# A change to a kernel

A Trainium2 kernel in raw Bass. Each change is traced through the code before it is run; then its result is given, and at the end why.

## The inputs

From the reference program:

~~~python
kernel_name = 'mk_macaron_d4_jaxref_r8_46a4c3'
~~~

The reference program's inputs, by name, type and shape:

~~~text
L0_attn_x: float32 [2, 1024, 128]
L0_attn_log_A: float32 [128]
L0_attn_B_w: float32 [128, 128]
L0_attn_B_b: float32 [128]
L0_attn_C_w: float32 [128, 128]
L0_attn_C_b: float32 [128]
L0_ffn_cn_w1: float32 [128, 128]
L0_ffn_cn_b1: float32 [128]
L0_ffn_cn_w2: float32 [128, 64]
L0_ffn_cn_b2: float32 [64]
L0_ffn_cn_w3: float32 [64, 32]
L0_ffn_cn_b3: float32 [32]
L0_ffn_cn_w4: float32 [32, 1]
L0_ffn_cn_b4: float32 [1]
L0_ffn_gc_w1: float32 [128, 64]
L0_ffn_gc_b1: float32 [64]
L0_ffn_gc_w2: float32 [64, 32]
L0_ffn_gc_b2: float32 [32]
L0_ffn_gc_w3: float32 [32, 1]
L0_ffn_gc_b3: float32 [1]
L0_ffn_adaptive_range: float32 [1]
L1_attn_Wq: float32 [128, 128]
L1_attn_bq: float32 [128]
L1_attn_Wk: float32 [128, 128]
L1_attn_bk: float32 [128]
L1_attn_Wv: float32 [128, 128]
L1_attn_bv: float32 [128]
L1_attn_Wo: float32 [128, 128]
L1_attn_bo: float32 [128]
L1_ffn_router_w: float32 [128, 8]
L1_ffn_up_w: float32 [7, 128, 512]
L1_ffn_gate_w: float32 [7, 128, 512]
L1_ffn_down_w: float32 [7, 512, 128]
L1_ffn_shared_up_w: float32 [128, 512]
L1_ffn_shared_gate_w: float32 [128, 512]
L1_ffn_shared_down_w: float32 [512, 128]
L2_attn_norm_w: float32 [128]
L2_attn_norm_b: float32 [128]
L2_attn_qkv_w: float32 [384, 128]
L2_attn_qkv_b: float32 [384]
L2_attn_proj_w: float32 [128, 128]
L2_attn_proj_b: float32 [128]
L2_ffn_w1_w: float32 [512, 128]
L2_ffn_w1_s: float32 [512]
L2_ffn_w2_w: float32 [512, 128]
L2_ffn_w2_s: float32 [512]
L2_ffn_h1_w: float32 [512, 512]
L2_ffn_h1_s: float32 [512]
L2_ffn_h2_w: float32 [512, 512]
L2_ffn_h2_s: float32 [512]
L2_ffn_w3_w: float32 [128, 512]
L2_ffn_w3_s: float32 [128]
L3_attn_norm1_w: float32 [128]
L3_attn_norm2_w: float32 [128]
L3_attn_g_wq: float32 [128, 128]
L3_attn_g_kv_down: float32 [128, 32]
L3_attn_g_k_up: float32 [32, 32]
L3_attn_g_v_up: float32 [32, 32]
L3_attn_g_wo: float32 [128, 128]
L3_attn_l_wq: float32 [128, 128]
L3_attn_l_wk: float32 [128, 32]
L3_attn_l_wv: float32 [128, 32]
L3_attn_l_wo: float32 [128, 128]
L3_ffn_Wg: float32 [128, 32]
L3_ffn_W1: float32 [32, 128, 64]
L3_ffn_W2: float32 [32, 64, 128]
L3_ffn_W3: float32 [32, 128, 64]
L3_ffn_Ws1: float32 [128, 128]
L3_ffn_Ws2: float32 [128, 128]
L3_ffn_Ws3: float32 [128, 128]
~~~

## The kernel

This version passes the check below. Parts that the changes do not touch are left out, as marked.

~~~python
from contextlib import ExitStack
import numpy as np
import concourse.bass as bass
from concourse import mybir
ALU = mybir.AluOpType
ACT = mybir.ActivationFunctionType
AX = mybir.AxisListType
F32 = mybir.dt.float32
BF16 = mybir.dt.bfloat16
U16 = mybir.dt.uint16
I32 = mybir.dt.int32
P = 128
D = 128
NB, T = 2, 1024
N = NB * T
NT = N // P
CH = 512
NC = N // CH
TPC = CH // P
LN_EPS = 1e-5
def columns(widths):
    at, out = 0, {}
# ... lines 23 to 36 left out
L3_COLS, L3_W = columns([
    ("router", 32), ("g_q", 128), ("g_qr", 128), ("g_down", 32), ("g_k", 32), ("g_krv", 64), ("g_o", 128), ("l_qkv", 352), ("l_o", 128),
    ("gcos", 64), ("gsin", 64), ("lcos", 64), ("lsin", 64), ("norm1", 1), ("norm2", 1)])
# ... lines 40 to 43 left out
    def __init__(self, eng, sem):
        self.eng, self.sem, self.n = eng, sem, 0
# ... lines 46 to 51 left out
    def chain(self, ins):
        self.after(self.did(ins))
class Core:
    def __init__(self, nc, ctx):
        self.nc, self.ctx = nc, ctx
        self.stage_sems = []
        self.x = self.sb(ctx, "x", [P, NT, D])
        self.xn_row = self.sb(ctx, "xn_row", [P, NT, ROW])
        self.xn = self.xn_row[:, :, 0:D]
        self.xnT = self.sb(ctx, "xnT", [P, N])
        self.stats = self.sb(ctx, "stats", [P, NT, 6])
        self.meanvar = self.sb(ctx, "meanvar", [P, NT, 2])
        self.rstd = self.sb(ctx, "rstd", [P, NT])
        self.zero = self.sb(ctx, "zero", [P, 8 * ROW])
        self.spare = self.sb(ctx, "spare", [P, NT + 8])
        self.mhalf = self.sb(ctx, "mhalf", [P, NT])
        self.const = self.sb(ctx, "const", [P, CONST_W])
        self.psum = ctx.enter_context(nc.psum_tensor("psum", [P, 8, CH], F32))
    def sb(self, ctx, name, shape, dt=F32):
        return ctx.enter_context(self.nc.sbuf_tensor(name, shape, dt))
# ... lines 72 to 75 left out
    def sem(self, ctx, name):
        s = self.nc.alloc_semaphore(name, num=self.first_stage_sem + len(self.stage_sems))
        self.stage_sems.append(s)
        return s
    def block(self, ctx):
        sems, self.stage_sems = self.stage_sems, []
# ... lines 82 to 87 left out
    def c(self, name):
        a, w = CONST_COLS[name]
        return self.const[:, a:a + w]
class LayerNorm:
    BANKS = (6, 7)
    def __init__(self, core, ctx, tag, x_in=None, banks=BANKS, ahead=0):
        self.k = core
        self.banks = banks
        self.ahead = ahead
        self.x_in = x_in
        self.var_ready = core.sem(ctx, tag + "var_ready")
        self.eps_added = core.sem(ctx, tag + "eps_added")
        self.rstd_ready = core.sem(ctx, tag + "rstd_ready")
        self.stat_step = core.sem(ctx, tag + "stat_step")
        self.xn_ready = core.sem(ctx, tag + "xn_ready")
        self.turned = core.sem(ctx, tag + "turned")
        self.xnT_ready = core.sem(ctx, tag + "xnT_ready")
    def statistics(self, v, c):
        k = self.k
        tiles = range(TPC * c, TPC * (c + 1))
# ... lines 108 to 121 left out
    def vector(self, v):
        self.statistics(v, self.ahead)
        for c in range(self.ahead, NC):
            if c + 1 < NC:
                self.statistics(v, c + 1)
            self.normalise(v, c)
# ... lines 128 to 144 left out
    def scalar(self, act, c):
        k = self.k
        act.wait_ge(self.turned, c + 1)
        act.activation(k.xnT[:, c * CH:(c + 1) * CH], k.psum[:, self.banks[c % 2], :], ACT.Copy).then_inc(self.xnT_ready, 1)
class Ahead:
    def __init__(self, core, ctx, tag, src, dst, behind=None):
        self.k, self.src, self.dst, self.behind = core, src, dst, behind
        self.stat_step = core.sem(ctx, tag + "stat_step")
        self.var_ready = core.sem(ctx, tag + "var_ready")
        self.eps_added = core.sem(ctx, tag + "eps_added")
        self.rstd_ready = core.sem(ctx, tag + "rstd_ready")
        self.xn_ready = core.sem(ctx, tag + "xn_ready")
    def statistics(self, v, c):
        k = self.k
        tiles = range(TPC * c, TPC * (c + 1))
# ... lines 160 to 182 left out
        rows = dram["x"][c * CH:(c + 1) * CH, :].rearrange("(t p) d -> p t d", p=P)
# ... lines 184 to 187 left out
    tile, name, sem = loads[0]
# ... lines 189 to 192 left out
    for tile, name, sem in loads[1:]:
# ... lines 194 to 196 left out
        for rows in (sorted_x[call], routed_y[call][0:sorted_x[call].shape[0], :]):
# ... lines 198 to 200 left out
def coupling_stage(core, w0, w0_in, tag, loading=None):
# ... lines 202 to 205 left out
    def w(name, rows=P):
        a, n = L0_COLS[name]
        return w0[0:rows, a:a + n]
    with ExitStack() as ctx:
        ln = LayerNorm(core, ctx, tag, core.x_in if loading else None)
# ... lines 211 to 221 left out
        slope = core.sb(ctx, tag + "slope", [P, 2])
# ... lines 223 to 270 left out
                s.chain(v.tensor_reduce(behind[:, :], core.c("earlier"), AX.X, ALU.add))
# ... lines 272 to 363 left out
    def w(name, rows=P):
        a, n = L0_COLS[name]
        return w0[0:rows, a:a + n]
    with ExitStack() as ctx:
        ln = LayerNorm(core, ctx, tag)
# ... lines 369 to 425 left out
def top1_stage(core, ahead, w1, w1_in, dram_experts, sorted_x, routed_y, cleared, scattered, returned, call, tag):
# ... lines 427 to 430 left out
    BLOCKS = (N + (E - 1) * (P - 1)) // P
# ... lines 432 to 439 left out
        ln = LayerNorm(core, ctx, tag, ahead=ahead)
# ... lines 441 to 455 left out
        table = core.sb(ctx, tag + "table", [P, BLOCKS], I32)
        experts = core.sb(ctx, tag + "experts", [P, E - 1, 3 * H])
        shared = core.sb(ctx, tag + "shared", [P, 3 * H])
        rows = core.sb(ctx, tag + "rows", [P, BLOCKS, ROW])
# ... lines 460 to 476 left out
        table_ready = core.sem(ctx, tag + "table_ready")
# ... lines 478 to 485 left out
        up_pe = core.sem(ctx, tag + "up_pe")
# ... lines 487 to 492 left out
        down_pe = core.sem(ctx, tag + "down_pe")
# ... lines 494 to 622 left out
            def down(k, e):
                pe.wait_ge(hidT_ready, k + 1)
                pe.wait_ge(out_read, k + NC - 1)
                for j in range(HT):
                    ins = pe.matmul(core.psum[:, DOWN[k % 2], 0:D], block_hidT[:, k % 2, j * P:(j + 1) * P], weights(e, DOWN_AT + j * P, D),
                                    start=(j == 0), stop=(j == HT - 1))
                ins.then_inc(down_pe, 1)
# ... lines 630 to 760 left out
    def w(name, j=0):
        a, n = L2_COLS[name]
        return w2[:, a + j * P:a + (j + 1) * P] if n > HT else w2[:, a + j:a + j + 1]
    with ExitStack() as ctx:
        ln = LayerNorm(core, ctx, tag, ahead=ahead)
# ... lines 766 to 771 left out
        up_pe = core.sem(ctx, tag + "up_pe")
# ... lines 773 to 868 left out
class Norm:
    BANKS = (6, 7)
    def __init__(self, core, ctx, tag, src, dst, rms=False, eps=LN_EPS, ahead=0, grow=None):
        self.ahead, self.grow = ahead, grow
        self.k, self.src, self.dst, self.rms, self.eps = core, src, dst, rms, eps
        self.square = core.sb(ctx, tag + "square", [P, NT])
        self.stat_step = core.sem(ctx, tag + "stat_step")
        self.var_ready = core.sem(ctx, tag + "var_ready")
        self.pool_step = core.sem(ctx, tag + "pool_step")
        self.rstd_ready = core.sem(ctx, tag + "rstd_ready")
        self.xn_ready = core.sem(ctx, tag + "xn_ready")
        self.turned = core.sem(ctx, tag + "turned")
        self.xnT_ready = core.sem(ctx, tag + "xnT_ready")
    def statistics(self, v, c):
        k = self.k
        tiles = range(TPC * c, TPC * (c + 1))
# ... lines 885 to 900 left out
    def vector(self, v):
        self.statistics(v, self.ahead)
        for c in range(self.ahead, NC):
            if c + 1 < NC:
                self.statistics(v, c + 1)
            self.normalise(v, c)
    def pool(self, g):
        k = self.k
        s = Steps(g, self.pool_step)
        for c in range(self.ahead, NC):
            a, b = TPC * c, TPC * (c + 1)
            g.wait_ge(self.var_ready, b - TPC * self.ahead)
            var, mean, r = k.meanvar[:, a:b, 1], k.meanvar[:, a:b, 0], k.rstd[:, a:b]
# ... lines 914 to 922 left out
    def tensor(self, pe, c):
        k = self.k
        if c >= 2:
            pe.wait_ge(self.xnT_ready, c - 1)
        for t in range(TPC):
            if c >= self.ahead:
                pe.wait_ge(self.xn_ready, TPC * (c - self.ahead) + t + 1)
            ins = pe.transpose(k.psum[:, self.BANKS[c % 2], t * P:(t + 1) * P], self.dst[:, TPC * c + t, :], k.c("ident"))
        ins.then_inc(self.turned, 1)
    def scalar(self, act, c, gain=1.0, bias=0.0):
        k = self.k
        act.wait_ge(self.turned, c + 1)
        act.activation(k.xnT[:, c * CH:(c + 1) * CH], k.psum[:, self.BANKS[c % 2], :], ACT.Identity, bias=bias, scale=gain).then_inc(self.xnT_ready, 1)
# ... lines 936 to 943 stand in the diff
        self.ks = core.sb(ctx, tag + "ks", [P, ring] + key_shape, BF16)
    @staticmethod
    def semaphores(core, tag, ring):
        spilled = [[core.weight_sem(core.ctx, f"{tag}spilled{i}{odd}") for odd in range(2)] for i in range(2)]
        return spilled, [core.weight_sem(core.ctx, f"{tag}stack_in{s}") for s in range(ring)]
    def blank(self, sp, zero, blanked):
        unused = slice(self.PARTS ** 2 * HD, P)
        k = self.ks[unused, :, :, :].rearrange("r s h t -> r (s h t)") if len(self.ks.shape) == 4 else self.ks[unused, :, :].rearrange("r s t -> r (s t)")
        for rows in (self.qs[unused, :, :, :, :].rearrange("r s f h t -> r (s f h t)"), k):
# ... lines 953 to 961 stand in the diff
        b, g = divmod(n, GPB)
        for half in range(HALVES):
            q = self.scratch[0][b, half, g, :, :, :].rearrange("i (d h) t -> (i d) (h t)", h=GROUP)
            sp.dma_start(self.qs[0:parts * parts * HD, slot, half, :, :].rearrange("r h t -> r (h t)"),
                         q.unsqueeze(1).broadcast_to([parts * HD, parts, GROUP * CH])).then_inc(sem, 16)
        k = self.scratch[1].rearrange("p b (g d h) t -> d p (b g) (h t)", d=HD, h=GROUP)
        for i in range(parts):
            rows = slice(i * parts * HD, (i + 1) * parts * HD)
            if self.scratch[1].shape[2] == P:
                sp.dma_start(self.ks[rows, slot, :, :].rearrange("r h t -> r (h t)"), k[:, :, n, :]).then_inc(sem, 16)
            else:
                sp.dma_start(self.ks[rows, slot, :], k[:, :, b, g * T:(g + 1) * T]).then_inc(sem, 16)
class Split:
# ... lines 975 to 1027 stand in the diff
        for c in range(half):
            self.sync(sp, c)
        self.stacks.landed(sp, half)
        self.stacks.load(sp, 0)
# ... lines 1032 to 1037 left out
HEADS, HD = 16, 8
GROUP = 4
def rope_project_stage(core, w3, w3_in, v_all, stacks, tag):
    nc = core.nc
    TILES = T // P
    Q, K = range(2)
    def w(name, rows=P):
        a, n = L1_COLS[name]
        return w3[0:rows, a:a + n]
    with ExitStack() as ctx:
        ln = LayerNorm(core, ctx, tag)
        sp_ = Split(core, ctx, tag, (P, P), stacks)
        wide = core.sb(ctx, tag + "wide", [P, 2, TILES, P])
        table = core.sb(ctx, tag + "table", [P, 2, T])
        bias = core.sb(ctx, tag + "bias", [P, 4])
        cosed = core.sb(ctx, tag + "cosed", [P, 2, CH])
        sined = core.sb(ctx, tag + "sined", [P, 2, CH])
        heads = core.sb(ctx, tag + "heads", [P, 2, 2, CH])
        wide_ready = core.sem(ctx, tag + "wide_ready")
        table_pe = core.sem(ctx, tag + "table_pe")
        table_ready = core.sem(ctx, tag + "table_ready")
# ... lines 1059 to 1061 left out
        v_ready = core.sem(ctx, tag + "v_ready")
# ... lines 1063 to 1074 left out
        def _(pe):
# ... lines 1076 to 1086 left out
            for c in range(NC):
# ... lines 1088 to 1094 left out
                if c >= 2:
                    pe.wait_ge(v_ready, c - 1)
# ... lines 1097 to 1099 left out
        def sources(c):
            return [heads[:, c % 2, i, :] for i in range(2)]
        @block.scalar
        def _(act):
            act.wait_ge(w3_in, 16)
            for f, name in enumerate(("cos", "sin")):
                for g in range(GROUP):
                    dst = wide[:, f, :, g * GROUP * HD:(g + 1) * GROUP * HD].rearrange("p k (d h) -> p k d h", h=GROUP)
                    src = w(name).rearrange("p (k d) -> p k d", d=HD).unsqueeze(3).broadcast_to([P, TILES, HD, GROUP])
                    act.activation(dst, src, ACT.Copy).then_inc(wide_ready, 1)
            ln.scalar(act, 0)
            act.wait_ge(table_pe, 1)
            act.activation(table[:, :, :].rearrange("p f t -> p (f t)"), core.psum[:, 0:4, :].rearrange("p b t -> p (b t)"), ACT.Copy).then_inc(table_ready, 1)
            act.activation(bias[:, :], core.psum[:, BIAS_BANK, :].rearrange("p (i q) -> p i q", q=P)[:, :, 0], ACT.Copy).then_inc(table_ready, 1)
            for c in range(1, NC):
                ln.scalar(act, c)
            for c in range(NC + 1):
# ... lines 1117 to 1120 left out
                if c < NC:
                    for i in range(2):
                        sp_.scalar_part(act, c, 0, i, sources(c)[i])
        @block.vector
        def _(v):
            v.wait_ge(w3_in, 16)
            ln.vector(v)
            v.wait_ge(table_ready, 2)
            def turn(c, n):
# ... lines 1130 to 1144 stand in the diff
                src = core.psum[:, V_BANK[c % 2], :].rearrange("p (t d) -> p t d", d=D)
                v.tensor_tensor(dst, src, w("v_b").unsqueeze(1).broadcast_to([P, TPC, D]), ALU.add).then_inc(v_ready, 1)
            def rest(c, p, i):
                if c >= 0:
                    sp_.vector_part(v, c, p, i, sources(c)[i])
# ... lines 1150 to 1169 left out
GPB = HEADS // GROUP
GROUPS = NB * GPB
HALVES = T // CH
KPH = KT // HALVES
def causal_blocks():
    out = []
    for half in range(HALVES):
        for kt in range(KPH * (half + 1)):
            at = max(half * CH, kt * P)
# ... lines 1179 to 1184 left out
def attend_guarded_stage(core, masks, masks_in, v_all, stacks, ones, w_out, w_out_in, b_out, out, tag, norms):
    nc = core.nc
    PARTS = Split.PARTS
    GUARDS = Stacks.GUARDS
    ROWS = GUARDS.start
    G = GROUP
# ... lines 1191 to 1194 left out
    SLOTS = 3
    MAX_BANK = (3, 4, 5)
    O_BANK = (6, 7)
    CHAIN = G * KPH
    blocks = causal_blocks()
    BLOCKS = len(blocks)
    units = []
    first_unit = []
    for b, (half, kt, at, wide, diagonal) in enumerate(blocks):
# ... lines 1204 to 1238 left out
    ahead = []
# ... lines 1240 to 1255 left out
        left = core.sb(ctx, tag + "left", [CHAIN, HALVES, P])
        rest = core.sb(ctx, tag + "rest", [CHAIN, 2, P])
# ... lines 1258 to 1432 left out
            def project(c, bank):
                pe.wait_ge(oT_ready, c + 1)
                for t in range(TPC):
                    ins = pe.matmul(core.psum[:, bank, t * P:(t + 1) * P], core.xnT[:, c * CH + t * P:c * CH + (t + 1) * P], w_out, start=True, stop=True)
                ins.then_inc(y_pe, 1)
# ... lines 1438 to 1561 left out
def attend_causal_stage(core, masks, masks_in, v_all, stacks, w_out, w_out_in, out, tag):
    nc = core.nc
    PARTS = Split.PARTS
    ROWS = PARTS ** 2 * HD
    G = GROUP
# ... lines 1567 to 1570 left out
    SLOTS = 3
    O_BANK = (6, 7)
    blocks = causal_blocks()
    BLOCKS = len(blocks)
    units = []
    first_unit = []
    for b, (half, kt, at, wide, diagonal) in enumerate(blocks):
# ... lines 1578 to 1686 left out
            def project(c, bank):
                pe.wait_ge(oT_ready, c + 1)
                for t in range(TPC):
                    ins = pe.matmul(core.psum[:, bank, t * P:(t + 1) * P], core.xnT[:, c * CH + t * P:c * CH + (t + 1) * P], w_out, start=True, stop=True)
                ins.then_inc(y_pe, 1)
# ... lines 1692 to 1793 left out
    PARTS = Split.PARTS
# ... lines 1795 to 1802 left out
    WIDE = P + window
# ... lines 1804 to 1868 left out
            def values(n, kt):
                pe.wait_ge(masked, n * KT + kt + 1)
                if kt == 0:
                    pe.wait_ge(vslot_ready, n + 1)
                    if n:
                        pe.wait_ge(o_ready, 2 * n - 1)
                if kt == KPH - 1 and n:
                    pe.wait_ge(o_ready, 2 * n)
                lo, hi = kt * P, kt * P + width(kt)
                edge = min(hi, (kt // KPH + 1) * CH)
                for a, b in ((lo, edge), (edge, hi)):
                    if a == b:
                        continue
                    for hh in range(G):
                        ins = pe.matmul(core.psum[32 * hh:32 * hh + 32, O_BANK + a // CH, a % CH:a % CH + b - a], vslot[:, n % 2, kt, :],
                                        probs[:, (n * KT + kt) % PROBS, hh, a - lo:b - lo], start=a % CH == 0 and (kt == 0 or a > lo), stop=kt in (KPH - 1, KT - 1),
                                        tile_position=(0, 32 * hh), skip_group_check=True)
                ins.then_inc(pv_pe, 1)
# ... lines 1887 to 1986 left out
    def w(name, rows=P):
        a, n = L2A_COLS[name]
        return w4[0:rows, a:a + n]
    with ExitStack() as ctx:
        last = LayerNorm(core, ctx, tag + "x_", ahead=NC - 1)
        ln = Norm(core, ctx, tag, core.xn, xr, ahead=NC - 1)
# ... lines 1993 to 2001 left out
        v_ready = core.sem(ctx, tag + "v_ready")
# ... lines 2003 to 2112 left out
def top4_stage(core, ahead, w5, w5_in, dram_experts, dram_factor, tag):
    nc = core.nc
    E, TOP, CAPACITY = 32, 4, 4 * N * 4 // 32
    PAIRS = E // 2
# ... lines 2117 to 2121 left out
    SLOTS, FACTORS, PRODS, HIDS = 6, 3, LAG + 2, 2
# ... lines 2123 to 2129 left out
    with ExitStack() as ctx:
        ln = LayerNorm(core, ctx, tag, banks=(0, 1), ahead=ahead)
# ... lines 2132 to 2143 left out
        before = core.sb(ctx, tag + "before", [P, P])
        turned = core.sb(ctx, tag + "turned", [P, NC, P])
# ... lines 2146 to 2169 left out
        up_pe = core.sem(ctx, tag + "up_pe")
# ... lines 2171 to 2175 left out
        down_pe = core.sem(ctx, tag + "down_pe")
# ... lines 2177 to 2285 left out
            def down(n):
                c, pair = n % NC, pair_of(n)
                if pair < 0:
                    pe.wait_ge(early_ready, n + 1)
                    left, weights = prod[:, n % PRODS, :], shared[:, 2, :]
                else:
                    pe.wait_ge(hid_ready, n - NC + 1)
                    left, weights = hid[:, n % HIDS, :], slot[:, pair % SLOTS, 2, :]
                for t in range(TPC):
                    ins = pe.matmul(core.psum[:, c, t * P:(t + 1) * P], left[:, t * P:(t + 1) * P], weights,
                                    start=pair < 0 and t == 0, stop=False, skip_group_check=True)
                ins.then_inc(down_pe, 1)
# ... lines 2298 to 2330 left out
        def _(v):
            s = Steps(v, dve_step)
            v.tensor_tensor(before[:, :], core.c("earlier"), core.c("ones"), ALU.subtract).then_inc(before_set, 1)
# ... lines 2334 to 2366 left out
            def weigh(n):
                pair, c = pair_of(n), n % NC
# ... lines 2369 to 2373 left out
                v.tensor_tensor(hid[:, n % HIDS, :], prod[:, n % PRODS, :], spread[:, pair % FACTORS, c * CH:(c + 1) * CH], ALU.mult).then_inc(hid_ready, 1)
            def multiply(n):
                v.wait_ge(silu_ready, n + 1)
                v.wait_ge(up_pe, n + 1)
                if n - PRODS < NC:
                    v.wait_ge(down_pe, n - PRODS + 1)
# ... lines 2380 to 2390 left out
            for c in range(NC):
                v.wait_ge(down_pe, STEPS - NC + c + 1)
                xs = core.x[:, TPC * c:TPC * (c + 1), :].rearrange("p t d -> p (t d)")
                s.did(v.scalar_tensor_tensor(xs, core.psum[:, c, :], 0.5, xs, ALU.mult, ALU.add))
def gqa_project_stage(core, w5, w5_in, v_all, stacks, kind, tag):
    nc = core.nc
    EPS = 1e-6
    KV = 4
    QK = D + KV * HD
    VW = KV * HD
    LATENT = 32
    def w(name, rows=P):
        a, n = L3_COLS[name]
        return w5[0:rows, a:a + n]
    with ExitStack() as ctx:
        xr = core.sb(ctx, tag + "xr", [P, NT, D])
        if kind == "g":
            ln = Norm(core, ctx, tag, core.x, xr, eps=LN_EPS * EPS, grow=1.0 + EPS)
            rise = core.sb(ctx, tag + "rise", [P, NT])
            shift = core.sb(ctx, tag + "shift", [P, NT])
            rise_step = core.sem(ctx, tag + "rise_step")
# ... lines 2412 to 2442 stand in the diff
            if kind == "g":
                g.tensor_scalar(rise[:, :], core.meanvar[:, :, 1], LN_EPS, None, ALU.add).then_inc(rise_step, 1)
# ... lines 2445 to 2451 left out
        def _(sp):
            sp_.sync_all(sp)
# ... lines 2454 to 2503 stand in the diff
                    project(c + 2)
                turn(c)
        @block.scalar
# ... lines 2507 to 2542 stand in the diff
                if kind == "g":
                    act.wait_ge(rise_step, 4)
                    for t in range(TPC * c, TPC * (c + 1)):
                        act.activation(core.xn[:, t, :], core.x[:, t, :], ACT.Identity, bias=shift[:, t:t + 1], scale=rise[:, t:t + 1]).then_inc(row_made, 1)
            for p in range(Split.PARTS):
# ... lines 2548 to 2600 stand in the diff
                    rest(c - 1, 2)
            rest(NC - 1, 1)
            rest(NC - 1, 2)
# ... lines 2604 to 2614 left out
def build(nc, dram, dram_out):
    with ExitStack() as ctx:
        core = Core(nc, ctx)
# ... lines 2618 to 2622 left out
        w5 = core.sb(ctx, "w5", [P, L3_W])
        masks = core.sb(ctx, "masks", [P, MASK_W], BF16)
        w0_in, w1_in, w2_in, w3_in, w4_in, w5_in, masks_in = (
            core.weight_sem(ctx, f"{n}_in") for n in ("w0", "w1", "w2", "w3", "w4", "w5", "masks"))
# ... lines 2627 to 2630 left out
        scratch = [nc.dram_tensor("scratch_q", (NB, HALVES, GPB, Split.PARTS, GROUP * HD, CH), BF16, kind="Internal").ap(),
                   nc.dram_tensor("scratch_k", (Split.PARTS, NB, P, T), BF16, kind="Internal").ap()]
        scratch3 = [scratch[0], nc.dram_tensor("scratch_k3", (Split.PARTS, NB, 4 * HD, T), BF16, kind="Internal").ap()]
        sems = {tag: Stacks.semaphores(core, tag, ring) for tag, ring in (("a1_", 3), ("ga_", 3), ("la_", 4))}
# ... lines 2635 to 2640 left out
        BLOCKS = N // P + 6
# ... lines 2642 to 2644 left out
        core.x_in = [core.weight_sem(ctx, f"x_in{c}") for c in range(NC)]
        core.const_in = core.weight_sem(ctx, "const_in")
        core.zero_set = core.weight_sem(ctx, "zero_set")
        core.mhalf_set = core.weight_sem(ctx, "mhalf_set")
        core.numbered = core.weight_sem(ctx, "numbered")
# ... lines 2650 to 2652 left out
        scan_stage(core, w0, "s_")
        coupling_stage(core, w0, w0_in, "c2_")
# ... lines 2655 to 2661 stand in the diff
        with ExitStack() as xctx:
            xr = core.sb(xctx, "h_xr", [P, NT, D])
            def both(ctx):
                first = Ahead(core, ctx, "f1_n_", core.x, core.xn)
                return [first, Ahead(core, ctx, "f1_r_", core.xn, xr, first)]
            mlp_stage(core, w2, w2_in, "f1_", 0, both)
            channels_stage(core, w4, w4_in, xr, "h_", only("h_n_"))
        mlp_stage(core, w2, w2_in, "f2_", 1, only("f2_n_"))
        factors = nc.dram_tensor("factors", (32, N), F32, kind="Internal").ap()
        top4_stage(core, NC - 1, w5, w5_in, dram["experts3"], factors, "t1_")
        for kind in "gl":
# ... lines 2673 to 2679 stand in the diff
                else:
                    attend_band_stage(core, masks, masks_in, v_all, stacks, 32, w5_("l_o"), w5_in, core.x, core.xn, "la_")
        top4_stage(core, 0, w5, w5_in, dram["experts3"], factors, "t2_")
        store_stage(core, dram_out, loads)
def packed(cols, width, parts):
    out = np.zeros((P, width), np.float32)
    for name, a in parts.items():
        at, w = cols[name]
# ... lines 2688 to 2694 left out
def laid_out(i):
# ... lines 2696 to 2698 left out
    for dst, src, sign in ((0, 2, 1), (1, 3, -1), (2, 0, -1), (3, 1, 1)):
# ... lines 2700 to 2715 left out
    def hidden(w, shared):
        both = np.concatenate([w, shared[None]])
        return both.reshape(8, P, 4, P)
    down = np.concatenate([i["L1_ffn_down_w"], i["L1_ffn_shared_down_w"][None]]).reshape(8, 4, P, P).transpose(0, 2, 1, 3)
# ... lines 2720 to 2724 left out
    def rope_tables(base, interleaved):
# ... lines 2726 to 2728 left out
        cos, sin = np.cos(angle), np.sin(angle)
        if interleaved:
            both = [np.stack(z, axis=-1).reshape(T, HD) for z in ((cos, cos), (-sin, sin))]
        else:
            both = [np.concatenate(z, axis=-1) for z in ((cos, cos), (-sin, sin))]
        return [z.reshape(T // P, P, HD).transpose(1, 0, 2).reshape(P, -1) for z in both]
    cos, sin = rope_tables(10000.0, False)
    def grouped(w):
        return w.reshape(w.shape[0], -1, GROUP, HD).swapaxes(2, 3).reshape(w.shape)
# ... lines 2738 to 2778 left out
def kernel(**inputs):
# ... lines 2780 to 2783 left out
    dram = {k[:-5]: nc.dram_tensor(k, v.shape, mybir.dt.from_np(v.dtype), kind="ExternalInput").ap() for k, v in arrays.items()}
# ... lines 2785 to 2788 left out
~~~

## The check

Each version is built for the chip and then run in the instruction-level simulator with its race detector on. The run must end, and the outputs must be finite and agree with the reference within bounds. A version can fail by a data race, a semaphore race, a deadlock, NaN or inf, wrong values, a read of memory that it has not written, or a refusal by the build. The simulator fills memory that was never written with NaN and refuses most reads of bytes that still belong to an earlier tile.

## Change 1, to the kernel above

~~~diff
--- before.py
+++ after.py
@@ -936,8 +936,8 @@
 class Stacks:
     PARTS = 3
     GUARDS = slice(96, 96 + PARTS)
-    def __init__(self, core, ctx, tag, sems, scratch, rows, key_shape, ring, ahead):
-        self.scratch, self.ring, self.ahead = scratch, ring, ahead
+    def __init__(self, core, ctx, tag, sems, scratch, rows, key_shape, ring, ahead, pair=1):
+        self.scratch, self.ring, self.ahead, self.pair = scratch, ring, ahead, pair
         self.spilled, self.stack_in = sems
         self.parts = [core.sb(ctx, f"{tag}parts{i}", [r, self.PARTS, 2, CH], BF16) for i, r in enumerate(rows)]
         self.qs = core.sb(ctx, tag + "qs", [P, ring, HALVES, GROUP, CH], BF16)
@@ -953,9 +953,11 @@
             dst = rows.bitcast(F32).rearrange("r (n c) -> r n c", c=CH)
             sp.dma_start(dst, zero[unused, 0:CH].unsqueeze(1).broadcast_to(dst.shape)).then_inc(blanked, 16)
     def landed(self, sp, chunks):
-        for i, transfers in enumerate((self.PARTS, 1)):
-            for odd in range(2):
-                sp.wait_ge(self.spilled[i][odd], 16 * transfers * chunks // 2)
+        for odd in range(2):
+            sp.wait_ge(self.spilled[0][odd], 16 * self.PARTS * chunks // 2)
+            steps = (chunks // self.pair + 1 - odd) // 2
+            if steps:
+                sp.wait_ge(self.spilled[1][odd], 16 * self.pair * steps)
     def load(self, sp, n):
         slot, parts = n % self.ring, self.PARTS
         sem = self.stack_in[slot]
@@ -975,53 +977,50 @@
     PARTS = 3
     def __init__(self, core, ctx, tag, rows, stacks):
         self.k, self.rows, self.scratch, self.stacks = core, rows, stacks.scratch, stacks
-        self.parts, self.spilled = stacks.parts, stacks.spilled
+        self.parts, self.spilled, self.pair = stacks.parts, stacks.spilled, stacks.pair
         self.rest = [core.sb(ctx, f"{tag}rest{i}", [r, CH]) for i, r in enumerate(rows)]
-        self.heads_pe = core.sem(ctx, tag + "heads_pe")
-        self.part_ready = core.sem(ctx, tag + "part_ready")
-        self.rest_ready = core.sem(ctx, tag + "rest_ready")
+        self.heads_pe = [core.sem(ctx, f"{tag}heads_pe{i}") for i in range(2)]
+        self.part_ready = [core.sem(ctx, f"{tag}part_ready{i}") for i in range(2)]
+        self.rest_ready = [core.sem(ctx, f"{tag}rest_ready{i}") for i in range(2)]
         self.blanked = core.sem(ctx, tag + "blanked")
-    def parted(self, c, p, i):
-        return 2 * (self.PARTS * c + p) + i + 1
-    def left(self, c, p, i):
-        return 2 * ((self.PARTS - 1) * c + p - 1) + i + 1
-    def scalar_part(self, act, c, p, i, source):
+    def parted(self, step, p):
+        return self.PARTS * step + p + 1
+    def left(self, step, p):
+        return (self.PARTS - 1) * step + p
+    def scalar_part(self, act, step, p, i, source):
         if p == 0:
-            act.wait_ge(self.heads_pe, 2 * c + i + 1)
-            if c >= 2:
-                act.wait_ge(self.spilled[i][c % 2], 16 * (self.PARTS, 1)[i] * (c // 2))
+            act.wait_ge(self.heads_pe[i], step + 1)
+            if step >= 2:
+                act.wait_ge(self.spilled[i][step % 2], 16 * (self.PARTS, self.pair)[i] * (step // 2))
         else:
-            act.wait_ge(self.rest_ready, self.left(c, p, i))
+            act.wait_ge(self.rest_ready[i], self.left(step, p))
             source = self.rest[i][:, :]
-        act.activation(self.parts[i][:, p, c % 2, :], source, ACT.Copy).then_inc(self.part_ready, 1)
-    def vector_part(self, v, c, p, i, source):
-        v.wait_ge(self.part_ready, self.parted(c, p - 1, i))
+        act.activation(self.parts[i][:, p, step % 2, :], source, ACT.Copy).then_inc(self.part_ready[i], 1)
+    def vector_part(self, v, step, p, i, source):
+        v.wait_ge(self.part_ready[i], self.parted(step, p - 1))
         if p > 1:
-            v.wait_ge(self.rest_ready, self.left(c, p - 1, i))
-        elif c:
-            v.wait_ge(self.rest_ready, self.left(c - 1, self.PARTS - 1, i))
-        v.tensor_tensor(self.rest[i][:, :], source if p == 1 else self.rest[i][:, :], self.parts[i][:, p - 1, c % 2, :],
-                        ALU.subtract).then_inc(self.rest_ready, 1)
-    def scalar(self, act, c, sources):
-        for p in range(self.PARTS):
-            for i, source in enumerate(sources):
-                self.scalar_part(act, c, p, i, source)
-    def vector(self, v, c, sources):
-        for p in range(1, self.PARTS):
-            for i, source in enumerate(sources):
-                self.vector_part(v, c, p, i, source)
-    def read(self, pe, c):
-        pe.wait_ge(self.rest_ready, self.left(c, 1, 1))
-        pe.wait_ge(self.part_ready, self.parted(c, 0, 1))
+            v.wait_ge(self.rest_ready[i], self.left(step, p - 1))
+        elif step:
+            v.wait_ge(self.rest_ready[i], self.left(step - 1, self.PARTS - 1))
+        v.tensor_tensor(self.rest[i][:, :], source if p == 1 else self.rest[i][:, :], self.parts[i][:, p - 1, step % 2, :],
+                        ALU.subtract).then_inc(self.rest_ready[i], 1)
+    def read(self, pe, step, i):
+        pe.wait_ge(self.rest_ready[i], self.left(step, 1))
+        pe.wait_ge(self.part_ready[i], self.parted(step, 0))
     def sync(self, sp, c):
         b, at = divmod(c * CH, T)
         for p in range(self.PARTS):
-            sp.wait_ge(self.part_ready, self.parted(c, p, 0))
+            sp.wait_ge(self.part_ready[0], self.parted(c, p))
             dst = self.scratch[0][b, at // CH, :, p, :, :]
             sp.dma_start(dst, self.parts[0][:, p, c % 2, :]).then_inc(self.spilled[0][c % 2], 16)
-        sp.wait_ge(self.part_ready, self.parted(c, self.PARTS - 1, 1))
-        dst = self.scratch[1][:, b, :, at:at + CH].rearrange("p r t -> r p t")
-        sp.dma_start(dst, self.parts[1][:, :, c % 2, :]).then_inc(self.spilled[1][c % 2], 16)
+        step, odd = divmod(c, self.pair)
+        if odd == self.pair - 1:
+            sp.wait_ge(self.part_ready[1], self.parted(step, self.PARTS - 1))
+            rows = self.rows[1] // self.pair
+            for k in range(self.pair):
+                b, at = divmod((step * self.pair + k) * CH, T)
+                dst = self.scratch[1][:, b, :, at:at + CH].rearrange("p r t -> r p t")
+                sp.dma_start(dst, self.parts[1][k * rows:(k + 1) * rows, :, step % 2, :]).then_inc(self.spilled[1][step % 2], 16)
     def sync_all(self, sp):
         half = NC // NB
         self.stacks.blank(sp, self.k.zero, self.blanked)
@@ -1130,15 +1129,15 @@
                 i, turned = ORDER[n]
                 v.wait_ge(qk_pe, 4 * c + n + 1)
                 if c:
-                    v.wait_ge(sp_.heads_pe, 2 * (c - 1) + i + 1)
+                    v.wait_ge(sp_.heads_pe[i], c)
                 at = c * CH % T
                 v.scalar_tensor_tensor((cosed, sined)[turned][:, i, :], core.psum[:, qk_bank(i, turned), :], bias[:, 2 * turned + i:2 * turned + i + 1],
                                        table[:, turned, at:at + CH], ALU.add, ALU.mult).then_inc(qk_read, 1)
             def total(c, i):
                 v.wait_ge(qk_read, 4 * c + 2 * i + 2)
                 if c >= 2:
-                    v.wait_ge(sp_.rest_ready, sp_.left(c - 2, 1, i))
-                v.tensor_tensor(heads[:, c % 2, i, :], cosed[:, i, :], sined[:, i, :], ALU.add).then_inc(sp_.heads_pe, 1)
+                    v.wait_ge(sp_.rest_ready[i], sp_.left(c - 2, 1))
+                v.tensor_tensor(heads[:, c % 2, i, :], cosed[:, i, :], sined[:, i, :], ALU.add).then_inc(sp_.heads_pe[i], 1)
             def values(c):
                 v.wait_ge(v_pe, c + 1)
                 dst = v_all[:, TPC * c:TPC * (c + 1), :]
@@ -2412,31 +2411,45 @@
             row_made = core.sem(ctx, tag + "row_made")
         else:
             ln = Norm(core, ctx, tag, core.xn, xr, rms=True, eps=EPS)
-        sp_ = Split(core, ctx, tag, (P, VW), stacks)
-        latent = core.sb(ctx, tag + "latent", [LATENT, N])
-        cosed = core.sb(ctx, tag + "cosed", [P, TPC, QK])
-        sined = core.sb(ctx, tag + "sined", [P, TPC, QK])
-        heads = core.sb(ctx, tag + "heads", [P, 2, TPC, QK])
-        square = core.sb(ctx, tag + "squares", [P, TPC, QK])
+        PAIR = stacks.pair
+        TILES = T // P
         HN = QK // HD
+        WIDE = 2 * QK + VW
+        sp_ = Split(core, ctx, tag, (P, PAIR * VW), stacks)
+        turn_by = core.sb(ctx, tag + "turn_by", [P, 2, TILES, HD * GROUP])
+        table = core.sb(ctx, tag + "table", [P, TILES, 2, QK])
+        both = core.sb(ctx, tag + "both", [P, TPC, 2, QK])
+        heads = core.sb(ctx, tag + "heads", [P, NC, TPC, QK])
+        square = core.sb(ctx, tag + "squares", [P, TPC, HN, HD])
         mean = core.sb(ctx, tag + "mean", [P, TPC, HN])
         root = core.sb(ctx, tag + "root", [P, TPC, HN])
         slope = core.sb(ctx, tag + "slope", [P, TPC, HN])
-        latent_pe = core.sem(ctx, tag + "latent_pe")
-        latent_ready = core.sem(ctx, tag + "latent_ready")
+        turn_by_ready = core.sem(ctx, tag + "turn_by_ready")
+        table_ready = core.sem(ctx, tag + "table_ready")
         qkv_pe = core.sem(ctx, tag + "qkv_pe")
         v_ready = core.sem(ctx, tag + "v_ready")
-        cos_step = core.sem(ctx, tag + "cos_step")
+        turned_by = core.sem(ctx, tag + "turned_by")
         dve_step = core.sem(ctx, tag + "dve_step")
         mean_ready = core.sem(ctx, tag + "mean_ready")
         root_ready = core.sem(ctx, tag + "root_ready")
         summed = core.sem(ctx, tag + "summed")
         squared = core.sem(ctx, tag + "squared")
         heads_ready = core.sem(ctx, tag + "heads_ready")
+        if kind == "g":
+            joined = core.sb(ctx, tag + "joined", [P, WIDE])
+            down_turned = core.sb(ctx, tag + "down_turned", [LATENT, P])
+            down_pe = core.sem(ctx, tag + "down_pe")
+            down_ready = core.sem(ctx, tag + "down_ready")
+            up_pe = core.sem(ctx, tag + "up_pe")
+            joined_ready = core.sem(ctx, tag + "joined_ready")
+            weights = joined[:, :]
+        else:
+            weights = w("l_qkv")
         block = core.block(ctx)
         QKV_BANK, T_BANK = (0, 1, 2, 3), (4, 5)
-        LAT_BANK = T_BANK
-        turned = [core.psum[0:n, bank, :] for n, bank in zip((D, VW), T_BANK)]
+        DOWN_BANK, UP_BANK = T_BANK
+        turned = [core.psum[0:n, bank, :] for n, bank in zip((D, PAIR * VW), T_BANK)]
+        PAIRS = TPC // 2
         @block.gpsimd
         def _(g):
             ln.pool(g)
@@ -2454,50 +2467,40 @@
         @block.tensor
         def _(pe):
             pe.wait_ge(w5_in, 16)
-            def down(c):
-                if kind == "g":
-                    pe.wait_ge(ln.xnT_ready, c + 1)
-                    if c >= 2:
-                        pe.wait_ge(latent_ready, c - 1)
-                    pe.matmul(core.psum[0:LATENT, LAT_BANK[c % 2], :], w("g_down"), core.xnT[:, c * CH:(c + 1) * CH],
-                              start=True, stop=True).then_inc(latent_pe, 1)
+            if kind == "g":
+                pe.transpose(core.psum[0:LATENT, DOWN_BANK, 0:P], w("g_down"), core.c("ident")).then_inc(down_pe, 1)
+                pe.wait_ge(down_ready, 1)
+                a = L3_COLS["g_k"][0]
+                pe.matmul(core.psum[:, UP_BANK, 0:3 * VW], down_turned[:, :], w5[0:LATENT, a:a + 3 * VW], start=True, stop=True).then_inc(up_pe, 1)
             def project(c):
+                pe.wait_ge(ln.xnT_ready, c + 1)
                 for t in range(TPC * c, TPC * (c + 1)):
                     if t >= TPC:
-                        pe.wait_ge(cos_step, 2 * (t - TPC + 1))
-                        pe.wait_ge(v_ready, t - TPC + 1)
-                    pe.wait_ge(ln.xnT_ready, c + 1)
-                    xt = core.xnT[:, t * P:(t + 1) * P]
-                    bank = core.psum[:, QKV_BANK[t % TPC], :]
-                    if kind == "l":
-                        ins = pe.matmul(bank[:, 0:2 * QK + VW], xt, w("l_qkv"), start=True, stop=True)
-                    else:
-                        pe.wait_ge(latent_ready, c + 1)
-                        lt = latent[:, t * P:(t + 1) * P]
-                        pe.matmul(bank[:, 0:D], xt, w("g_q"), start=True, stop=True)
-                        pe.matmul(bank[:, QK:QK + D], xt, w("g_qr"), start=True, stop=True)
-                        pe.matmul(bank[:, D:QK], lt, w("g_k", LATENT), start=True, stop=True)
-                        ins = pe.matmul(bank[:, QK + D:2 * QK + VW], lt, w("g_krv", LATENT), start=True, stop=True)
-                    ins.then_inc(qkv_pe, 1)
+                        pe.wait_ge(turned_by, (t - TPC) // 2 + 1)
+                        pe.wait_ge(v_ready, (t - TPC) // 2 + 1)
+                    pe.matmul(core.psum[:, QKV_BANK[t % TPC], 0:WIDE], core.xnT[:, t * P:(t + 1) * P], weights, start=True, stop=True).then_inc(qkv_pe, 1)
             def turn(c):
                 pe.wait_ge(heads_ready, c + 1)
-                if kind == "g":
-                    pe.wait_ge(latent_ready, NC)
                 if c:
-                    sp_.read(pe, c - 1)
-                for i, (a, n) in enumerate(((0, D), (D, VW))):
-                    for t in range(TPC):
-                        ins = pe.transpose(core.psum[0:n, T_BANK[i], t * P:(t + 1) * P], heads[:, c % 2, t, a:a + n], core.c("ident"))
-                    ins.then_inc(sp_.heads_pe, 1)
+                    sp_.read(pe, c - 1, 0)
+                for t in range(TPC):
+                    ins = pe.transpose(core.psum[:, T_BANK[0], t * P:(t + 1) * P], heads[:, c, t, 0:D], core.c("ident"))
+                ins.then_inc(sp_.heads_pe[0], 1)
+                step, odd = divmod(c, PAIR)
+                if step and not odd:
+                    sp_.read(pe, step - 1, 1)
+                rows = slice(odd * VW, (odd + 1) * VW)
+                for t in range(TPC):
+                    ins = pe.matmul(core.psum[rows, T_BANK[1], t * P:(t + 1) * P], heads[:, c, t, D:QK], core.c("ident"), start=True, stop=True, tile_position=(0, odd * VW))
+                if odd == PAIR - 1:
+                    ins.then_inc(sp_.heads_pe[1], 1)
             ln.tensor(pe, 0)
             ln.tensor(pe, 1)
-            down(0)
+            if kind == "g":
+                pe.wait_ge(joined_ready, 4)
+            project(0)
             ln.tensor(pe, 2)
-            down(1)
             ln.tensor(pe, 3)
-            project(0)
-            down(2)
-            down(3)
             project(1)
             for c in range(NC):
                 if c + 2 < NC:
@@ -2507,36 +2510,46 @@
         def _(act):
             act.wait_ge(w5_in, 16)
             gain = w("norm1" if kind == "g" else "norm2")
-            def compressed(c):
-                if kind == "g":
-                    act.wait_ge(latent_pe, c + 1)
-                    act.activation(latent[:, c * CH:(c + 1) * CH], core.psum[0:LATENT, LAT_BANK[c % 2], :], ACT.Copy).then_inc(latent_ready, 1)
-            def values(t):
-                act.wait_ge(cos_step, 2 * (t + 1))
-                act.activation(v_all[:, t, :], core.psum[:, QKV_BANK[t % TPC], 2 * QK:2 * QK + VW], ACT.Copy).then_inc(v_ready, 1)
+            def values(k):
+                t = 2 * k
+                act.wait_ge(turned_by, k + 1)
+                bank = QKV_BANK[t % TPC]
+                act.activation(v_all[:, t:t + 2, :], core.psum[:, bank:bank + 2, 2 * QK:WIDE], ACT.Copy).then_inc(v_ready, 1)
             def part(c, p):
-                for i in range(2):
-                    sp_.scalar_part(act, c, p, i, turned[i])
-            ln.scalar(act, 0, gain=gain)
-            ln.scalar(act, 1, gain=gain)
-            compressed(0)
-            ln.scalar(act, 2, gain=gain)
-            compressed(1)
-            ln.scalar(act, 3, gain=gain)
-            compressed(2)
-            compressed(3)
-            for k in range(TPC):
+                sp_.scalar_part(act, c, p, 0, turned[0])
+                step, odd = divmod(c, PAIR)
+                if odd == PAIR - 1:
+                    sp_.scalar_part(act, step, p, 1, turned[1])
+            if kind == "g":
+                act.wait_ge(down_pe, 1)
+                act.activation(down_turned[:, :], core.psum[0:LATENT, DOWN_BANK, 0:P], ACT.Copy).then_inc(down_ready, 1)
+                act.activation(joined[:, 0:D], w("g_q"), ACT.Copy).then_inc(joined_ready, 1)
+                act.activation(joined[:, QK:QK + D], w("g_qr"), ACT.Copy).then_inc(joined_ready, 1)
+                act.wait_ge(up_pe, 1)
+                act.activation(joined[:, D:QK], core.psum[:, UP_BANK, 0:VW], ACT.Copy).then_inc(joined_ready, 1)
+                act.activation(joined[:, QK + D:WIDE], core.psum[:, UP_BANK, VW:3 * VW], ACT.Copy).then_inc(joined_ready, 1)
+            a = L3_COLS[kind + "cos"][0]
+            by_tile = w5[:, a:a + 2 * TILES * HD].unsqueeze(2).broadcast_to([P, 2 * TILES * HD, GROUP])
+            act.activation(turn_by[:, :, :, :].rearrange("p f k (d h) -> p (f k d) h", h=GROUP), by_tile, ACT.Copy).then_inc(turn_by_ready, 1)
+            act.wait_ge(turn_by_ready, 1)
+            for f in range(2):
+                dst = table[:, :, f, :].rearrange("p k (g r) -> p k g r", r=HD * GROUP)
+                act.activation(dst, turn_by[:, f, :, :].unsqueeze(2).broadcast_to([P, TILES, HN // GROUP, HD * GROUP]), ACT.Copy).then_inc(table_ready, 1)
+            for c in range(NC):
+                ln.scalar(act, c, gain=gain)
+            for k in range(PAIRS):
                 values(k)
             for c in range(NC):
                 act.wait_ge(summed, c + 1)
-                act.activation(square[:, :, :], heads[:, c % 2, :, :], ACT.Square).then_inc(squared, 1)
+                dst = square[:, :, :, :].rearrange("p t (g h) d -> p (t g) d h", h=GROUP)
+                act.activation(dst, heads[:, c, :, :].rearrange("p t (g d h) -> p (t g) d h", d=HD, h=GROUP), ACT.Square).then_inc(squared, 1)
                 if c:
                     part(c - 1, 0)
                 act.wait_ge(mean_ready, c + 1)
                 act.activation(root[:, :, :], mean[:, :, :], ACT.Sqrt).then_inc(root_ready, 1)
                 if c + 1 < NC:
-                    for t in range(TPC * (c + 1), TPC * (c + 2)):
-                        values(t)
+                    for k in range(PAIRS):
+                        values(PAIRS * (c + 1) + k)
                 if c:
                     part(c - 1, 1)
                     part(c - 1, 2)
@@ -2548,53 +2561,45 @@
                 part(NC - 1, p)
         @block.vector
         def _(v):
-            v.wait_ge(w5_in, 16)
             s = Steps(v, dve_step)
             ln.vector(v)
-            def table(name, t):
-                a, n = L3_COLS[kind + name]
-                tab = w5[:, a + (t % (T // P)) * HD:a + (t % (T // P)) * HD + HD]
-                return tab.unsqueeze(1).unsqueeze(3).broadcast_to([P, HN // GROUP, HD, GROUP])
-            def grouped(a):
-                return a.rearrange("p (g d h) -> p g d h", d=HD, h=GROUP)
-            def by_head(a):
-                return a.rearrange("p t (g d h) -> p (t g) h d", d=HD, h=GROUP)
+            v.wait_ge(table_ready, 2)
+            def products(c, k):
+                t = TPC * c + 2 * k
+                v.wait_ge(qkv_pe, t + 2)
+                if c:
+                    v.wait_ge(summed, c)
+                bank = QKV_BANK[2 * k]
+                at = t % TILES
+                v.tensor_tensor(both[:, 2 * k:2 * k + 2, :, :].rearrange("p t f q -> p t (f q)"), core.psum[:, bank:bank + 2, 0:2 * QK],
+                                table[:, at:at + 2, :, :].rearrange("p t f q -> p t (f q)"), ALU.mult).then_inc(turned_by, 1)
+            def rest(c, p):
+                sp_.vector_part(v, c, p, 0, turned[0])
+                step, odd = divmod(c, PAIR)
+                if odd == PAIR - 1:
+                    sp_.vector_part(v, step, p, 1, turned[1])
             def per_head(a):
                 return a.rearrange("p t (g h) -> p (t g) h", h=GROUP)
-            def products(c, tiles):
-                if c:
-                    v.wait_ge(summed, c)
-                for k in tiles:
-                    t = c * TPC + k
-                    ps = core.psum[:, QKV_BANK[k], :]
-                    v.wait_ge(qkv_pe, t + 1)
-                    for dst, a, name in ((cosed, 0, "cos"), (sined, QK, "sin")):
-                        v.tensor_tensor(grouped(dst[:, k, :]), grouped(ps[:, a:a + QK]), table(name, t), ALU.mult).then_inc(cos_step, 1)
-            def rest(c, p):
-                for i in range(2):
-                    sp_.vector_part(v, c, p, i, turned[i])
-            products(0, range(TPC))
-            for c in range(NC):
-                hc = heads[:, c % 2, :, :]
-                v.wait_ge(cos_step, 2 * TPC * (c + 1))
-                if c >= 2:
-                    v.wait_ge(sp_.heads_pe, 2 * (c - 1))
-                v.tensor_tensor(hc, cosed[:, :, :], sined[:, :, :], ALU.add).then_inc(summed, 1)
+            for k in range(PAIRS):
+                products(0, k)
+            for c in range(NC):
+                hc = heads[:, c, :, :]
+                v.wait_ge(turned_by, PAIRS * (c + 1))
+                v.tensor_tensor(hc, both[:, :, 0, :], both[:, :, 1, :], ALU.add).then_inc(summed, 1)
                 if c + 1 < NC:
-                    products(c + 1, (0, 1))
+                    products(c + 1, 0)
                 v.wait_ge(squared, c + 1)
-                s.chain(v.tensor_reduce(per_head(mean[:, :, :]), by_head(square[:, :, :]), AX.X, ALU.add))
+                s.chain(v.tensor_reduce(mean[:, :, :], square[:, :, :, :], AX.X, ALU.add))
                 v.tensor_scalar(mean[:, :, :], mean[:, :, :], 1.0 / HD, EPS, ALU.mult, ALU.add).then_inc(mean_ready, 1)
                 if c + 1 < NC:
-                    products(c + 1, (2, 3))
+                    products(c + 1, 1)
                 if c:
                     rest(c - 1, 1)
                 v.wait_ge(root_ready, c + 1)
                 s.chain(v.reciprocal(root[:, :, :], root[:, :, :]))
-                s.chain(v.tensor_tensor(slope[:, :, :], root[:, :, :], root[:, :, :], ALU.mult))
+                s.chain(v.scalar_tensor_tensor(slope[:, :, :], root[:, :, :], -0.5, root[:, :, :], ALU.mult, ALU.mult))
                 s.chain(v.tensor_tensor(slope[:, :, :], slope[:, :, :], mean[:, :, :], ALU.mult))
-                s.chain(v.tensor_scalar(slope[:, :, :], slope[:, :, :], -0.5, 1.5, ALU.mult, ALU.add))
-                s.chain(v.tensor_tensor(root[:, :, :], root[:, :, :], slope[:, :, :], ALU.mult))
+                s.chain(v.scalar_tensor_tensor(root[:, :, :], slope[:, :, :], 1.5, root[:, :, :], ALU.add, ALU.mult))
                 h4 = hc.rearrange("p t (g d h) -> p (t g) d h", d=HD, h=GROUP)
                 v.tensor_tensor(h4, h4, per_head(root[:, :, :]).unsqueeze(2).broadcast_to([P, TPC * HN // GROUP, HD, GROUP]), ALU.mult).then_inc(heads_ready, 1)
                 if c:
@@ -2655,7 +2660,7 @@
         top1_stage(core, 0, w1, w1_in, dram["experts1"], sorted_x[0], routed_y[0], cleared, scattered, returned, 0, "m1_")
         with ExitStack() as actx:
             v_all = core.sb(actx, "a1_v_all", [P, NT, D])
-            stacks = Stacks(core, actx, "a1_", sems["a1_"], scratch, (P, P), [GROUP, T], 3, 2)
+            stacks = Stacks(core, actx, "a1_", sems["a1_"], scratch, (P, P), [GROUP, T], 3, 1)
             rope_project_stage(core, w3, w3_in, v_all, stacks, "p1_")
             attend_guarded_stage(core, masks, masks_in, v_all, stacks, dram["ones"], w3_("o"), w3_in, (w3_("ones", 1), w3_("o_b", 1)), core.x, "a1_", only("a1_n_"))
         top1_stage(core, NC - 1, w1, w1_in, dram["experts1"], sorted_x[1], routed_y[1], cleared, scattered, returned, 1, "m2_")
@@ -2673,7 +2678,7 @@
             with ExitStack() as actx:
                 v_all = core.sb(actx, kind + "_v_all", [P, NT, 32])
                 tag, ring = (("ga_", 3), ("la_", 4))[kind == "l"]
-                stacks = Stacks(core, actx, tag, sems[tag], scratch3, (P, 4 * HD), [T], ring, 2)
+                stacks = Stacks(core, actx, tag, sems[tag], scratch3, (P, 2 * 4 * HD), [T], ring, 1, pair=2)
                 gqa_project_stage(core, w5, w5_in, v_all, stacks, kind, kind + "p_")
                 if kind == "g":
                     attend_causal_stage(core, masks, masks_in, v_all, stacks, w5_("g_o"), w5_in, core.xn, "ga_")
~~~

### Trace

1. The diff, in order.
 - `Stacks.__init__`: new `pair`. `landed`: new counts for `spilled[1]`.
 - `Split`: `heads_pe`, `part_ready` and `rest_ready` become one semaphore per operand; counts go by `step`; `sync` spills keys once per `pair` chunks.
 - Rope stage: `turn` and `total` use the per-operand semaphores.
 - GQA setup: `turn_by`, `table`, `both`, `heads` with NC slots, 4-D `square`, `joined`, `down_turned`; bank 5 holds 64 rows.
 - GQA PE: fused weights, one 352-column projection per tile, keys turned by matmul.
 - GQA ACT: tables, joined weights, paired values. GQA DVE: paired products, merged Newton step.
 - `build`: `ahead` 2 to 1; GQA keys get 64 rows and `pair=2`.

2. `landed`. With `pair=1`, chunks=2, steps are (2+1)//2=1 and 2//2=1, so 16 each. With `pair=2`, chunks//pair=1: odd=0 gives 1 and waits 32, odd=1 gives 0 and is skipped. `sync(1)` issues two DMAs on `spilled[1][0]`, 32 in all. At chunks=4 both parities wait 32, and steps 0 and 1 supply it. Each threshold is the full total issued so far on its semaphore, so partial DMA increments cannot meet it early.

3. `Split` counts. Part p of step s is increment 3s+p+1 and rest p is 2s+p, which is 2s+1 and 2s+2. Does DVE overwrite `rest` while ACT reads it? DVE at p=2 waits for `parted(step, 1)`, and at the next step's p=1 for 3s+1; both follow ACT's read. Parts slot reuse at step 2 waits 48 for q; in rope the key waits 16·1·1. GQA has key steps 0 and 1 only, in separate slots. Counts hold.

4. Rope. `turn` at c waits `heads_pe[i]` >= c, the total of c-1, which releases `cosed[:, i]` and `sined[:, i]`. `total` at c=2 waits `rest_ready[i]` >= 1, DVE's read of heads slot 0. ACT's earlier read comes before it, because that rest waited for part 0. Closed.

5. Joined weights. `g_down` [128,32] transposes into bank 4 rows 0:32, 128 columns. The matmul has K=32 and M=128, over 3·32=96 columns starting at `g_k`, into bank 5. `g_k` and `g_krv` stand adjacent (32+64) in `L3_COLS`. ACT writes 0:128, 160:288, 128:160 and 288:352, the whole of 352. PE waits `joined_ready` 4 before `project(0)`, so bank 5 is also read out before later key turns. The product is (x·down)·k regrouped, finite and equal up to rounding.

6. Tables. Columns `gcos`,`gsin` or `lcos`,`lsin` are 128 adjacent, equal to 2·8·8. The broadcast writes (f k d) by h; `turn_by_ready` guards the second read. Each tile gets 5 groups of 32, which is QK=160 in (g d h) order. DVE dropped its `w5_in` wait; does it still read `w5`? It reads only `table`, after `table_ready` 2. Closed.

7. Projection banks. Tile 4 waits `turned_by` 1 and `v_ready` 1, tile 6 waits 2, tile 8 waits (4)//2+1=3, tile 15 waits 6. Products k reads two banks after `qkv_pe` t+2; values k reads them after `turned_by` k+1; PE refills after `v_ready`. No bank sees two engines at once. An operand spanning banks is allowed for VectorE reads; the Trainium skill's errata page says one instruction may read several PSUM banks.

8. `both`. Products of c wait `summed` c, so the sum of c-1 has read it. The sum of c waits `turned_by` 2(c+1). `heads` has a slot per chunk, so the dropped `heads_pe` wait is not needed.

9. Squares. `square` is [t,20,8] viewed as (t g) d h: t stride 160 and g stride 32 merge. The source is (g d h), giving 20×8×4 on both sides. The reduction over the last 8 yields [4,20] in (g h) order, which is what `per_head` reads. ACT rewrites `square` at c+1 after `summed` c+2, issued behind the chained reduction. Newton: -0.5·r·r, times mean, then (+1.5)·r, as before.

10. Key turn. The stationary operand is `heads[:, c, t, D:QK]` [128,32] and the moving operand is the identity [128,128], so the output is 32×128, the transpose. For c odd it lands in partitions 32:64 with tile position (0,32), matching the start-partition rule in the Trainium skill's TensorE page. Does `start=True` for the second chunk harm the first? The PSUM page limits clearing to bits in the written quadrants, and every group here is a single matmul. ACT and DVE read bank 5 rows 0:64 only after `heads_pe[1]`, incremented on the odd chunk's last matmul. At c=2 PE waits `read(0, 1)`: `rest_ready[1]` 1 and `part_ready[1]` 1, covering both readers. The bank is safe.

11. Cycle test. ACT runs all `ln.scalar` before values(0), while PE issues `ln.tensor` 3 before `project(1)`, the first projection needing `v_ready`. In loop 0, ACT's values(3) needs `turned_by` 4; DVE issues products(1,1) before its wait on `root_ready` 1. PE's `project(2)` needs `v_ready` 4, then turn(0) needs `heads_ready` 1. ACT in loop 1 asks `heads_pe[0]` 1 after squaring chunk 1, and DVE's rest(0,1) follows that. In loop 2, part(1,0) takes both operands, and rest(1,1) precedes `heads_ready` 3. In the last loop nothing new is projected; the tail handles chunk 3 and key step 1. SP at `sync(1)` waits `part_ready[1]` 3, supplied in ACT's loop 2, while part(2,0) in loop 3 needs only the spill of chunk 0. No cycle.

12. Spill shapes. `rows`=64//2=32; k=0,1 copy partitions 0:32 and 32:64, each [32,3,512], to chunks 2·step+k. `scratch3[1]` has 32 rows, so they fit.

13. Space. `latent`, `cosed`, `sined` and old `heads` free 18432 bytes; the new ones take 2048+10240+5120+10240+1408+512=29568, growth 11136. Other totals are left out. The consumers of `self.ahead` are also left out; fewer early loads remove pressure on the ring. The semaphore allotment grows by a few per stage; its base is unseen.

14. Weighing. The riskiest new access is the paired key block in bank 5, closed by `if step and not odd: sp_.read(pe, step - 1, 1)` together with `heads_pe[1]` on the odd chunk. Small doubt stays over space and the unseen `ahead` users. The forecast is that the version passes.

Verdict before the run: it passes the check (chance of passing: 85 in 100).

### Result

The version passed the check. It also gave the right result on a Trainium2 chip.

## Why change 1 passed

A near version failed with a data race:

~~~text
PsumBankConflict: PSUM bank conflict (core 0): Activation READ(psum) and the earlier DVE READ(psum) both use PSUM bank 0, partitions 0-31, and nothing orders them: the earlier instruction is DVE instruction #1598 and engine Activation is only synchronized with DVE instructions through #1597.
Prior Instruction I-14958 : DVE TensorTensor wait:S[gp_qkv_pe]>=2 out=[dt.float32@gp_both_set:[[1280, 128], [1, 640]]] in=[dt.float32@psum_set:[[4096, 128], [512, 2], [1, 320]], dt.float32@gp_table_set:[[2560, 128], [1, 640]]] op=AluOpType.mult  update:S[gp_turned_by]++1
[cut]
~~~

From that version to this one:

~~~diff
--- before.py
+++ after.py
@@ -2513,5 +2513,5 @@
             def values(k):
                 t = 2 * k
-                act.wait_ge(qkv_pe, t + 2)
+                act.wait_ge(turned_by, k + 1)
                 bank = QKV_BANK[t % TPC]
                 act.activation(v_all[:, t:t + 2, :], core.psum[:, bank:bank + 2, 2 * QK:WIDE], ACT.Copy).then_inc(v_ready, 1)
~~~

The easiest break is the paired read of the projection banks. `products(c, k)` on VectorE reads columns `0:2 * QK` of banks 2k and 2k+1. `values` on ScalarE reads columns `2 * QK:WIDE` of the same two banks. No bytes overlap. However, the Trainium skill's PSUM page says two different engines in one bank and 32-partition quadrant collide, a read against a read and at disjoint columns included.

The near version let ACT start at `act.wait_ge(qkv_pe, t + 2)`. That is the threshold the DVE product waits for, `S[gp_qkv_pe]>=2` in the message, so both readers were released together. The message names the pair: an ACT read against the DVE TensorTensor I-14958 in bank 0, with ACT synchronised one DVE instruction short of it.

Here `act.wait_ge(turned_by, k + 1)` waits for the increment attached to that very product. For k=0 it needs 1, which `products(0, 0)` gives; for k=7 it needs 8, the last product's increment. Since a product waits for `qkv_pe`, ACT also inherits the matmuls' completion.

Before refilling a pair, PE waits for both `turned_by` and `v_ready` at `(t - TPC) // 2 + 1`. Tile 4 needs 1 and tile 15 needs 6, so neither reader is still in the bank.

The trace in hindsight. Step 7 decides the case: it states that values k reads "after `turned_by` k+1" and that "PE refills after `v_ready`". Step 14 ranked the key block in bank 5 as riskiest, while the near version's run shows that the value read was the fragile spot; the bank 5 order also holds. The growth recounts to 29568 - 18432 = 11136 bytes. Step 13 left open the space total, the semaphore base and the users of `self.ahead`; step 6 rested partly on the left-out bodies of `statistics` and `normalise`, which `ln.vector` calls, for the dropped `w5_in` wait. The pass settles all four for this build.

To carry over. When two engines read different columns of one PSUM bank and the waits are regrouped into pairs, check that the second reader's wait covers the first reader's completion, not only the matmul that feeds both.
